# A change to a kernel

A Trainium2 kernel in raw Bass. Each change is traced through the code before it is run; then its result is given, and at the end why.

## The inputs

From the reference program:

~~~python
kernel_name = 'mk_adj_preln_d2_adj_r2_659172'
_drawn_inputs = setup_inputs
def setup_inputs(seed: int=0):
    np.random.seed(seed)
    _w = jnp.asarray
    def _rec_inputs():
        import jax
        import jax.numpy as jnp
        _gk = jax.random.key(seed)
        x = -0.0005207 + 1.001 * jax.random.normal(jax.random.fold_in(_gk, 1), (8192, 128), jnp.float32)
        _a = jax.random.bernoulli(jax.random.fold_in(_gk, 2), 0.00195312, (8192, 8192))
        _a = jnp.logical_or(_a, jnp.swapaxes(_a, -1, -2))
        _a = jnp.logical_or(_a, jnp.eye(8192, dtype=bool))
        _af = _a.astype(jnp.float32)
        adj = _af
        return (x, adj)
    x, adj = _rec_inputs()
    def _L0_gnn_setup():
        import jax, jax.numpy as jnp
        import numpy as np
        N = 4096
        D = 128
        ALPHA = 0.2
        NEG_INF = -9000000000000000.0
        key = jax.random.key(seed)
        k1, k2, k3, k4, k5, k6 = jax.random.split(key, 6)
        inputs = jax.random.normal(k1, (N, D), dtype=jnp.float32)
        adj = (jax.random.uniform(k2, (N, N)) < 32.0 / N).astype(jnp.float32)
        adj = jnp.maximum(adj, jnp.eye(N, dtype=jnp.float32))
        cmt_weight = jax.random.uniform(k3, (N, 1), dtype=jnp.float32)
        W = jax.random.normal(k4, (D, D), dtype=jnp.float32) * (1.0 / np.sqrt(D))
        a1 = jax.random.normal(k5, (D, 1), dtype=jnp.float32) * 0.1
        a2 = jax.random.normal(k6, (D, 1), dtype=jnp.float32) * 0.1
        return {'inputs': inputs, 'adj': adj, 'cmt_weight': cmt_weight, 'W': W, 'a1': a1, 'a2': a2}
    _L0_gnn_all = _L0_gnn_setup()
    _L0_gnn_in = {k: v for k, v in _L0_gnn_all.items() if k in ('cmt_weight', 'W', 'a1', 'a2')}
    del _L0_gnn_all
    def _L1_gnn_setup():
        import jax, jax.numpy as jnp
        import numpy as np
        N = 10000
        D = 128
        F = 128
        K = F // 8
        key = jax.random.key(seed)
        k1, k2, k3, k4, k5 = jax.random.split(key, 5)
        h = jax.random.normal(k1, (N, D), dtype=jnp.float32)
        adj = jax.random.uniform(k2, (N, N), dtype=jnp.float32)
        W1 = jax.random.normal(k3, (D, K), dtype=jnp.float32) * 0.05
        W2 = jax.random.normal(k4, (K, D, F), dtype=jnp.float32) * 0.05
        b = jax.random.normal(k5, (K, F), dtype=jnp.float32) * 0.05
        return {'h': h, 'adj': adj, 'W1': W1, 'W2': W2, 'b': b}
    _L1_gnn_all = _L1_gnn_setup()
    _L1_gnn_in = {k: v for k, v in _L1_gnn_all.items() if k in ('W1', 'W2', 'b')}
    del _L1_gnn_all
    return {'x': x, 'adj': adj, 'L0_gnn_cmt_weight': _L0_gnn_in['cmt_weight'], 'L0_gnn_W': _L0_gnn_in['W'], 'L0_gnn_a1': _L0_gnn_in['a1'], 'L0_gnn_a2': _L0_gnn_in['a2'], 'L1_gnn_W1': _L1_gnn_in['W1'], 'L1_gnn_W2': _L1_gnn_in['W2'], 'L1_gnn_b': _L1_gnn_in['b']}
def setup_inputs(seed=0):
    import zlib
    import numpy as np
    out = dict(_drawn_inputs(seed))
    spreads = {}
    factors = {'L0_gnn_a1': 6.427, 'L1_gnn_b': 6.357}
    for name, (base, spread) in spreads.items():
        noise = np.random.default_rng([zlib.crc32(name.encode()), seed]).standard_normal(out[name].shape)
        drawn = base * np.exp(spread * noise) if base else spread * noise
        out[name] = jnp.asarray(drawn.astype(out[name].dtype))
    for name, factor in factors.items():
        out[name] = (out[name] * factor).astype(out[name].dtype)
    return out
~~~

## The kernel

This version passes the check below. Parts that the changes do not touch are left out, as marked.

~~~python
from contextlib import ExitStack
import concourse.bass as bass
from concourse import mybir
FP32 = mybir.dt.float32
BF16 = mybir.dt.bfloat16
FP32R = mybir.dt.float32r
U8 = mybir.dt.uint8
U32 = mybir.dt.uint32
ALU = mybir.AluOpType
ACT = mybir.ActivationFunctionType
AX = mybir.AxisListType
EPS = 1e-5
SLOPE = 0.2
EDGE = 64.0
def build(nc, x, adj, W, a1, a2, W1, W2, b, out):
    N, D = x.shape
    K = W1.shape[1]
    P = 128
    T = 8
    BLK = P * T
    NB = N // BLK
    NT = NB * T
    C = T // 2
    HB = 512
    IT = NB // 2
    HT = T // 2
    assert NB == T and BLK == 2 * HB and D == P
# ... lines 28 to 37 stand in the diff
    credit_d = nc.dram_tensor("credit_d", [1, P], FP32).ap()
    ctx = ExitStack()
    with ctx:
        def sb(name, shape, dt=FP32):
            return ctx.enter_context(nc.sbuf_tensor(name, shape, dt))
        def bank(name):
            return ctx.enter_context(nc.psum_tensor(name, [P, HB], FP32))
        def sem(name):
            return ctx.enter_context(nc.semaphore(name))
        adj_sb = sb("adj_sb", [P, 4, HT * BLK])
        wh_mask = sb("wh_mask", [P, NT * (D + 2) + BLK * T // 2])
        mt = sb("mt", [P, 2, Y, BLK])
        msgs_at = nc.sbuf_base - 4 * (NT * (D + 2) + BLK * T // 2 + C * BLK)
        msgs = nc.alloc_sbuf_tensor_at("msgs", [P, NT, 2, D], FP32R, offset=msgs_at)
        mask32 = sb("mask32", [P, 2, 2, BLK], FP32R)
        p_sb = sb("p_sb", [P, 4, BLK])
        prod = sb("prod", [P, K, D])
        zb = sb("zb", [P, 2, BLK])
        ut = sb("ut", [P, T, D + 1])
        small = sb("small", [P, HB + D])
# ... lines 58 to 60 left out
        ident = sb("ident", [P, P])
# ... lines 62 to 65 left out
        xt = sb("xt", [P, T, D])
# ... lines 67 to 77 left out
        bcol = sb("bcol", [P, NT])
        qcol = sb("qcol", [P, NT])
        zcol = sb("zcol", [P, NT])
# ... lines 81 to 85 left out
        hsum = sb("hsum", [P, 2 * NB])
        hsum1 = sb("hsum1", [P, 1])
        whsum = sb("whsum", [P, D])
        den = sb("den", [P, T])
        empty = sb("empty", [P, T])
        rden = sb("rden", [P, T])
        whx = wh_mask[:, 0:NT * (D + 2)].rearrange("p (n f) -> p n f", f=D + 2)
        wh = whx[:, :, 0:D]
        fcol = whx[:, :, D:D + 2]
        w_sb = wx_sb[:, 0:D]
        wa = wx_sb[:, D:D + 2]
# ... lines 97 to 107 stand in the diff
        hT4 = p_sb[:, 2, :].rearrange("p (s n) -> p s n", s=2)
        stat8 = p_sb[:, 3, 0:NT * 6].rearrange("p (t s) -> p t s", s=6)
        mv8 = p_sb[:, 3, NT * 6:NT * 8].rearrange("p (t s) -> p t s", s=2)
        std8 = p_sb[:, 3, NT * 8:NT * 9]
        rstd8 = p_sb[:, 3, NT * 9:NT * 10]
        masks = adj_sb[:, :, :].rearrange("p s n -> p (s n)").bitcast(U8)\
            .rearrange("p (s i y n b) -> p s i y n b", s=4, i=2, y=Y, b=4)
        masks_w = adj_sb[:, :, :].rearrange("p s n -> p (s n)")\
# ... lines 116 to 123 stand in the diff
        hw_ps = [bank("hw_ps0"), bank("hw_ps1")]
        u_ps = ot_ps[2]
        h_ps = bank("h_ps")
        zbf = zb[:, :, :].rearrange("p s n -> p (s n)")
        acc_ps = [*mt_ps, *ot_ps[0:2]]
        y_ps = [*hw_ps, u_ps, h_ps]
        ROW = D + 1
        GROUPS = [(0, 3), (3, 6), (6, 8)]
        NODE = h_ps[:, D:D + K]
        BIAS = h_ps[:, D + K:D + K + D]
        par_in = sem("par_in")
        w2_in = sem("w2_in")
        x_in = [sem(f"x_in{i}") for i in range(NB)]
        consts = sem("consts")
        setup_pe = sem("setup_pe")
        setup_act = sem("setup_act")
# ... lines 140 to 152 left out
        z0_copied = sem("z0_copied")
        z_stored = sem("z_stored")
        zb_in = sem("zb_in")
        adj_in = [sem(f"adj_in{q}") for q in range(4)]
# ... lines 157 to 166 left out
        xt_in = sem("xt_in")
# ... lines 168 to 196 left out
        out_stored = sem("out_stored")
# ... lines 198 to 206 left out
        def dve_count(first, t, ib):
            return sum(on_dve(first, v, h) for v in range(NT) for h in range(2) if (v, h) <= (t, ib))
        def act_count(first, t, ib):
            return sum(not on_dve(first, v, h) for v in range(NT) for h in range(2) if (v, h) <= (t, ib))
        first_dve = dve_count(True, NT, 0)
        first_act = act_count(True, NT, 0)
        def ends_block(jg):
            return isinstance(jg, int) and jg == IT - 1
        def attention_loop(eng, turn, start_block=None, end_block=None, alone=False):
            def one_block(ib, finish, last):
# ... lines 217 to 219 left out
                    turn(ib * IT, ib, 0, finish, False)
                with eng.Fori(1 if alone or not finish else 0, IT - 1) as jg:
                    turn(ib * IT + jg, ib, jg, finish, False)
                turn(ib * IT + IT - 1, ib, IT - 1, finish, last)
                if end_block:
                    end_block(ib)
            one_block(0, False, False)
            with eng.Fori(0, NB - 2) as before:
                one_block(before + 1, True, False)
            one_block(NB - 1, True, True)
        @block.sync
# ... lines 231 to 238 stand in the diff
                n = 2 * i + p
                block = maskT_d[bass.ds(2 * jg + p, 1), bass.ds(ib, 1), :, :, :, :]
                sp.wait_ge(squared, n + 1)
                sp.sem_inc(past_sp, 1)
                for a in range(A):
                    sp.dma_start(block[:, :, :, :, a, :].rearrange("j i y (x s) w -> (j i s) (y x) w", s=SQ),
                                 sq[a * SQ:(a + 1) * SQ, :, :]).then_inc(sq_stored, 16)
                sp.wait_ge(sq_stored, 16 * A * (n + 1))
                sp.sem_inc(past_sp, 1)
                sp.wait_ge(p_ready, READY + T * (n - 1))
                sp.sem_inc(past_sp, 1)
                sp.dma_start(mt[:, p, :, :], block.rearrange("j i y p a w -> (j i p) y (a w)")).then_inc(mt_in[p], 16)
            def turn(i, ib, jg, finish, last):
                for p in range(2):
# ... lines 253 to 262 stand in the diff
                        turn_back(i - 1, ib - 1, IT - 1, p)
            attention_loop(sp, turn, alone=True)
            for p in range(2):
                turn_back(NB * IT - 1, NB - 1, IT - 1, p)
            for q in range(4):
                sp.wait_ge(adj_cast[q], NB * IT)
            def load_messages(s):
                sp.dma_start(msgs[:, s * T:(s + 1) * T, :, :].rearrange("p n c f -> p (n c f)").bitcast(FP32),
                             msg_d[:, s * T:(s + 1) * T, :].rearrange("p n f -> p (n f)").bitcast(FP32))\
                  .then_inc(msgs_in[s], 16)
            def load_masks(ii, s):
                q = s % 4
                if isinstance(ii, int) and s >= 4:
                    sp.wait_ge(conv_dve, dve_count(True, (s - 3) * T - 1, 1))
                    sp.wait_ge(conv_act, act_count(True, (s - 3) * T - 1, 1))
                elif not isinstance(ii, int):
                    sp.wait_ge(conv_dve, first_dve + (ii - 1) * NT + (s - 3) * T)
                    sp.sem_inc(past_sp, 1)
                    done = act_count(True, (s + 5) * T - 1, 1) if s < 4 else first_act + (s - 3) * T
                    sp.wait_ge(conv_act, (ii - 1) * NT + done)
                    sp.sem_inc(past_sp, 1)
                sp.dma_start(masks_w[:, q, :, :],
                             maskT_d[s, bass.ds(2 * ii, 2), :, :, :, :].rearrange("i y p a w -> p (i y) (a w)"))\
                  .then_inc(masks_in[q], 16)
            def load_kept(ii):
                sp.wait_ge(out_ready, ii * 4 + 4)
                sp.dma_start(keeps[:, :, :], keep_d[:, bass.ds(2 * T * ii, 2 * T), :]).then_inc(keeps_in, 16)
            for s in range(4):
                load_masks(0, s)
            for r in range(4):
                sp.wait_ge(p_used[r], 4 * NB * IT)
            for s in range(NB - 1):
                sp.wait_ge(kept, (s + 1) * T + 2)
# ... lines 296 to 299 left out
            with sp.Fori(0, NB // 2 - 1) as before:
                for s in range(NB):
                    load_masks(before + 1, s)
                sp.wait_ge(kept, NT + 2)
                load_kept(before + 1)
        @block.gpsimd
        def _(pool):
            pool.sem_inc(prod_read, 1)
            pool.sem_inc(kept, 1)
            pool.memset(ident[:, :], 0.0).then_inc(consts, 1)
            pool.memset(ident16[:, :], 0.0).then_inc(consts, 1)
            pool.wait_ge(consts, 2)
            for m in (ident, ident16):
# ... lines 313 to 321 left out
            def confirm(p, count):
                pool.wait_ge(msg_out[p], 16 * count)
                pool.wait_ge(keep_out[p], 16 * count)
                pool.sem_inc(kept, 1)
# ... lines 326 to 333 left out
            def finish_tile(p, u, m):
# ... lines 335 to 340 left out
                pool.sem_inc(past_pool, 1)
                pool.tensor_copy(high, msg32[:, :]).then_inc(cut_step, 1)
                pool.wait_ge(cut_step, 2 * m + 1)
                pool.tensor_tensor(low, msg32[:, :], high.bitcast(FP32), ALU.subtract).then_inc(cut_step, 1)
                pool.wait_ge(cut_step, 2 * m + 2)
                pool.sem_inc(past_pool, 1)
                pool.dma_start(msg_d[:, bass.ds(m, 1), :].bitcast(FP32), msg[:, p:p + 1, :].bitcast(FP32))\
                    .then_inc(msg_out[p], 16)
                pool.wait_ge(node_copied, 2 * m + 3)
                pool.wait_ge(xn_done, m + 1)
                pool.sem_inc(past_pool, 1)
# ... lines 352 to 358 stand in the diff
            for i in range(2, NB):
                rows = wh[:, T * i:T * (i + 1), :]
                pool.tensor_tensor(rows, rows, bcol[:, T * i:T * (i + 1)].unsqueeze(2).to_broadcast([P, T, D]),
                                   ALU.mult).then_inc(wh_scaled2, 1)
            pool.wait_ge(z_stored, 16)
            def start_block(ib, last):
                if not last:
                    if not (isinstance(ib, int) and ib == 0):
                        pool.wait_ge(zb_in, 16 * ib)
                    pool.wait_ge(p_ready, READY + T * NB * ib)
                    load_z(ib + 1)
            def finish_block(ib):
                with pool.Fori(0, IT) as jg:
                    for p in range(2):
                        u = ib * IT + jg
# ... lines 374 to 381 left out
            pool.wait_ge(sq_stored, 16 * A * NB * NB)
            for mi in range(T):
# ... lines 384 to 386 left out
                else:
                    pool.wait_ge(keep_out[1 - p], 16 * (u + 1))
                    pool.sem_inc(kept, 1)
# ... lines 390 to 401 left out
            pool.sem_inc(kept, 1)
        @block.scalar
        def _(act):
            act.dma_start(w_sb[:, :], W).then_inc(par_in, 16)
            act.dma_start(a12[:, 0:1], a1).then_inc(par_in, 16)
            act.dma_start(a12[:, 1:2], a2).then_inc(par_in, 16)
            act.dma_start(b_sb[:, :], b).then_inc(par_in, 16)
            act.dma_start(wcat[:, K * D:K * D + K], W1).then_inc(par_in, 16)
            act.sem_inc(node_copied, 1)
            act.sem_inc(hw_scaled[0], 1)
            act.sem_inc(hw_scaled[1], 1)
            act.wait_ge(setup_pe, 2)
            act.activation(tr_sb[:, :], u_ps[:, 0:D], ACT.Copy).then_inc(setup_act, 1)
            act.activation(w1T, u_ps[0:K, D:2 * D], ACT.Copy).then_inc(setup_act, 1)
            act.wait_ge(setup_pe, 4)
            act.activation(wa[:, :], h_ps[:, 0:2], ACT.Copy).then_inc(setup_act, 1)
            act.activation(wcat[:, K * D + K:], h_ps[:, D:2 * D], ACT.Copy).then_inc(setup_act, 1)
            act.wait_ge(consts, 7)
            act.sem_inc(out_stored, 32)
            def deviation(i):
                act.wait_ge(mv8_done, i + 1)
                act.activation(std8[:, T * i:T * (i + 1)], mv8[:, T * i:T * (i + 1), 1], ACT.Sqrt, bias=eps[:, :])\
                   .then_inc(std8_done, 1)
            def project(i):
                for g in range(2):
                    act.wait_ge(xnT_done, 2 * i + g + 1)
                    if i:
                        act.wait_ge(wh_done, 3 * (i - 1) + 2 + g)
                    act.activation(hT4[:, g, :], mt_ps[g][:, :], ACT.Relu,
                                   accum_out=hsum[:, 2 * i + g:2 * i + g + 1]).then_inc(hT_done, 1)
                for g, (t0, t1) in enumerate(GROUPS):
                    act.wait_ge(wh_done, 3 * i + g + 1)
# ... lines 434 to 440 stand in the diff
                ins = act.activation(m8[:, t:t + HT // 2, :].rearrange("p t n -> p (t n)"),
                                     adj_sb[:, q, part * (HT // 2) * BLK:(part + 1) * (HT // 2) * BLK], ACT.Copy,
                                     scale=EDGE)
                if part == 1:
                    ins.then_inc(adj_cast[q], 1)
            deviation(0)
            for i in range(NB):
                if i + 1 < NB:
                    deviation(i + 1)
                project(i)
                if 1 <= i <= 4:
                    cast((i - 1) // 2, (i - 1) % 2, 1)
            for q in (2, 3):
                for part in range(2):
                    cast(q, part, 1)
            act.wait_ge(setup_dve, 13)
            act.activation(zcol[:, :], zcol[:, :], ACT.Exp, scale=1.0 - SLOPE).then_inc(setup_act, 1)
            act.activation(qcol[:, :], fcol[:, :, 1], ACT.Exp, bias=shifts[:, 1:2], scale=SLOPE - 1.0)\
               .then_inc(setup_act, 1)
# ... lines 460 to 473 stand in the diff
            def finish_tile(k, p, u, m, t, pb, relu_done=False):
                if k == 1:
                    act.wait_ge(mv_done, m + 2)
                    act.activation(std[:, :], mv[:, 1:2], ACT.Sqrt, bias=eps[:, :]).then_inc(std_done, 1)
                if k == 2:
                    if not relu_done:
                        relu_h(m)
                    act.wait_ge(node_done, m + 1)
                    act.activation(node[:, :], NODE, ACT.Copy).then_inc(node_copied, 1)
                    act.wait_ge(kept, m + 1)
                    act.activation(keep[:, p, D:2 * D], BIAS, ACT.Copy).then_inc(node_copied, 1)
                    act.wait_ge(node_copied, 2 * m + 3)
                    act.wait_ge(prod_read, m + 1)
                if k >= 2:
                    for g in ((0, 1) if k == 2 else (2, 3)):
                        act.wait_ge(hw_done, 4 * m + g + 1)
                        for j in range(4):
                            head = 4 * g + j
                            ins = act.activation(prod[:, head, :], hw_ps[g % 2][:, j * D:(j + 1) * D], ACT.Copy,
                                                 scale=node[:, head:head + 1])
# ... lines 494 to 501 stand in the diff
                    act.wait_ge(den_read, ib)
                for h, (t0, t1) in enumerate(GROUPS):
                    if h < 2:
                        act.wait_ge(ot_done, 2 * ib + h + 1)
                    else:
                        act.wait_ge(p_used[3], 4 * IT * (ib + 1))
                    act.activation(ut[:, t0:t1, :].rearrange("p t f -> p (t f)"),
                                   ot_ps[h][:, 0:(t1 - t0) * ROW], ACT.Copy).then_inc(ot_copied, 1)
            def turn(i, ib, jg, finish, last):
                for p in range(2):
                    n = 2 * i + p
                    for k in range(C):
                        if ends_block(jg) and p == 1 and k == 2:
                            load_xt(ib)
                        if ends_block(jg) and p == 1 and k == 3:
                            copy_sums(ib)
                        if k < 2 and not last:
                            for part in range(2):
                                cast(2 * p + k, part, i + 2)
                        if finish:
                            u = i - IT
                            finish_tile(k, p, u, 2 * u + p, 2 * jg + p, ib - 1)
            attention_loop(act, turn)
            def convert(ii, first, t):
                s, r = t // T, t % 2
                for ib in range(2):
                    if not on_dve(first, t, ib):
# ... lines 529 to 535 stand in the diff
                act.wait_ge(y_turned, 4 * ii + 4)
                act.activation(yT[:, 2 * ib * HB:(2 * ib + 1) * HB], acc_ps[2 * ib][:, :], ACT.Copy, scale=1.0 / EDGE)\
# ... lines 538 to 545 stand in the diff
                mi, at = t // PERIOD, t % PERIOD
                if mi < T:
                    m = (NB - 1) * T + mi
                    u, p = (NB - 1) * IT + mi // 2, mi % 2
                    if at == 0:
                        finish_tile(1, p, u, m, mi, NB - 1)
                    elif at == 3:
                        relu_h(m)
                    elif at == 4:
                        finish_tile(2, p, u, m, mi, NB - 1, True)
                    elif at == 6:
                        finish_tile(3, p, u, m, mi, NB - 1)
                if t >= 2:
                    convert(0, True, t)
            act.wait_ge(prod_read, NT + 1)
            with act.Fori(1, NB // 2) as ii:
                for t in range(NT):
                    convert(ii, False, t)
                    if t == 0:
                        take_bank(ii - 1, 0)
                        take_bank(ii - 1, 1)
                    if t in (10, 16):
                        store_out(ii - 1, t == 16)
            for h in range(2):
                take_bank(NB // 2 - 1, h)
            for h in range(2):
                store_out(NB // 2 - 1, h)
            act.wait_ge(out_stored, 16 * NB + 32)
        @block.tensor
        def _(pe):
            pe.sem_inc(hps_done, 1)
            pe.sem_inc(y_turned, 4)
            def idle_run(count):
                for _ in range(count):
                    pe.matmul(hw_ps[0][:, :], zeros16[:, :], zeros16[:, :].unsqueeze(1).to_broadcast([P, 4, P]),
                              start=True, stop=True)
            pe.wait_ge(consts, 7)
            idle_run(24)
            pe.wait_ge(par_in, 80)
            pe.transpose(u_ps[:, 0:D], w_sb[:, :], ident[:, :]).then_inc(setup_pe, 1)
            pe.transpose(u_ps[0:K, D:2 * D], wcat[:, K * D:K * D + K], ident[:, :]).then_inc(setup_pe, 1)
            pe.wait_ge(setup_act, 2)
            pe.matmul(h_ps[:, 0:2], tr_sb[:, :], a12[:, :], start=True, stop=True).then_inc(setup_pe, 1)
            pe.matmul(h_ps[:, D:2 * D], w1T, b_sb[:, :], start=True, stop=True).then_inc(setup_pe, 1)
            pe.wait_ge(setup_act, 4)
            def turn_x(i, g):
# ... lines 592 to 594 left out
                for j in range(4):
                    ins = pe.transpose(mt_ps[g][:, j * D:(j + 1) * D], xn8[:, i % 2, 4 * g + j, :], ident[:, :])
                ins.then_inc(xnT_done, 1)
            def project(i):
                for g, (t0, t1) in enumerate(GROUPS):
                    if i:
                        pe.wait_ge(wh_copied, 3 * (i - 1) + g + 1)
                    for t in range(t0, t1):
# ... lines 603 to 605 left out
                        if t == t1 - 1:
# ... lines 607 to 617 left out
            pe.wait_ge(hT_done, 2 * NB)
            pe.wait_ge(setup_dve, 4)
            pe.transpose(h_ps[0:2, 0:P], ext[:, :], ident[:, :]).then_inc(setup_pe, 1)
            pe.wait_ge(setup_dve, 6)
            pe.matmul(h_ps[:, HB // 2:HB // 2 + 2], ones[0:2, :], extd[:, :], start=True, stop=True)\
              .then_inc(setup_pe, 1)
            pe.wait_ge(setup_act, 5)
            for t in range(T):
                ins = pe.matmul(hw_ps[t // 4][:, t % 4 * P:(t % 4 + 1) * P], zcol[:, t:t + 1].to_broadcast([P, P]),
                                ident[:, :], start=True, stop=True)
                if t % 4 == 3:
# ... lines 629 to 634 stand in the diff
                    pe.matmul(h_ps[:, D:D + K + D], hT[:, :], wcat[:, K * D:], start=True, stop=True)\
                      .then_inc(node_done, 1)
                if k >= 2:
                    for g in ((0, 1) if k == 2 else (2, 3)):
                        pe.wait_ge(hw_scaled[g % 2], 2 * m + g // 2 + 1)
                        pe.matmul(hw_ps[g % 2][:, :], hT[:, :], wcat[:, g * HB:(g + 1) * HB], start=True, stop=True)\
                          .then_inc(hw_done, 1)
            def finish_turn_h(m):
                pe.wait_ge(xn_done, m + 1)
                pe.wait_ge(node_copied, 2 * m + 1)
                pe.transpose(h_ps[:, 0:D], xn[:, :], ident[:, :]).then_inc(hps_done, 1)
# ... lines 646 to 652 left out
            def turn(i, ib, jg, finish, last):
                if not finish and not (isinstance(jg, int) and jg == 0):
                    pe.wait_ge(wh_scaled2, NB - 2)
                for p in range(2):
                    n = 2 * i + p
                    m = 2 * (i - IT) + p
                    for k in range(C):
                        for b_ in range(2):
                            r = 2 * (k % 2) + b_
                            pe.wait_ge(p_ready, READY + 2 * (C * n + k) + b_ + 1)
                            end = ends_block(jg) and p == 1 and k == C - 1 and b_ == 1
                            rows = whx[:, bass.ds((2 * jg + p) * T + 2 * k + b_, 1), 0:ROW].rearrange("p t f -> p (t f)")
# ... lines 665 to 671 stand in the diff
                            if finish and k == 2 and b_ == 0:
                                finish_turn_h(m)
                        if finish:
                            finish_tile(k, m, ib - 1)
            attention_loop(pe, turn, start_block)
            def turn_result(ii):
                pe.wait_ge(y_act, 2 * ii + 2)
                pe.wait_ge(y_dve, 2 * ii + 2)
                pe.wait_ge(out_ready, 4 * ii + 4)
# ... lines 681 to 687 stand in the diff
                    s, r = t // T, t % 2
                    if s == NB - 1:
                        pe.wait_ge(cut_step, 2 * t + 2)
                    elif t % T == 0:
                        pe.wait_ge(msgs_in[s], 16)
                    for ib in range(2):
                        if t == 0 and not first:
                            pe.wait_ge(y_act, 2 * (ii - 1) + ib + 1)
                            pe.wait_ge(y_dve, 2 * (ii - 1) + ib + 1)
                        if first and on_dve(first, t, ib):
                            pe.wait_ge(conv_dve, dve_count(True, t, ib))
                        elif first:
                            pe.wait_ge(conv_act, act_count(True, t, ib))
                        elif on_dve(first, t, ib):
                            pe.wait_ge(conv_dve, first_dve + (ii - 1) * NT + t + 1)
                        else:
                            pe.wait_ge(conv_act, first_act + (ii - 1) * NT + t + 1)
                        pe.sem_inc(past_pe, 1)
                        for c in range(2):
                            for h in range(2):
                                ins = pe.matmul(acc_ps[2 * ib + h][:, :], msgs[:, t, c, :],
                                                mask32[:, r, ib, h * HB:(h + 1) * HB],
                                                start=t == 0 and c == 0, stop=t == NT - 1 and c == 1)
# ... lines 711 to 728 left out
        def _(dve):
            dve.sem_inc(mv_done, 1)
            dve.sem_inc(out_ready, 4)
            dve.sem_inc(p_ready, READY)
            def statistics(i):
                dve.wait_ge(x_in[i], 16 * Y)
                for n in range(T * i, T * (i + 1)):
                    ins = dve.bn_stats(stat8[:, n, :], wh[:, n, :])
# ... lines 737 to 741 left out
            def norm(i):
# ... lines 743 to 747 left out
                for t in range(T):
                    n = T * i + t
                    ins = dve.tensor_scalar(xn8[:, i % 2, t, :], wh[:, n, :], mv8[:, n, 0:1], rstd8[:, n:n + 1],
# ... lines 751 to 757 left out
            def turn_squares(n, p, count):
                for h in range(2):
                    dve.wait_ge(adj_cast[2 * p + h], count)
                if not (isinstance(n, int) and n == 0):
                    dve.wait_ge(sq_stored, 16 * A * n)
                dve.transpose(sq_t, m8w).then_inc(squared, 1)
            turn_squares(0, 0, 1)
            dve.wait_ge(wh_copied, 3 * NB)
            dve.sem_inc(setup_dve, 1)
# ... lines 767 to 770 left out
            dve.wait_ge(setup_pe, 5)
            dve.tensor_reduce(ext2[:, :], h_ps[0:2, 0:P], AX.X, ALU.max).then_inc(setup_dve, 1)
            dve.wait_ge(setup_dve, 5)
            dve.tensor_scalar(extd[:, :], ident[0:2, 0:2], ext2[:, 0:1], None, ALU.mult).then_inc(setup_dve, 1)
            dve.wait_ge(setup_pe, 6)
            dve.tensor_copy(gmm[:, :], h_ps[:, HB // 2:HB // 2 + 2]).then_inc(setup_dve, 1)
# ... lines 777 to 782 left out
            dve.tensor_scalar(zcol[:, :], fcol[:, :, 0], gmm[:, 0:1], shifts[:, 2:3], ALU.add, ALU.min)\
               .then_inc(setup_dve, 1)
            dve.tensor_scalar(hrep[:, :], ones[:, :], hsum1[:, :], None, ALU.mult).then_inc(setup_dve, 1)
            dve.wait_ge(setup_act, 7)
            for i in range(2):
                rows = wh[:, T * i:T * (i + 1), :]
                dve.tensor_tensor(rows, rows, bcol[:, T * i:T * (i + 1)].unsqueeze(2).to_broadcast([P, T, D]),
                                  ALU.mult).then_inc(wh_scaled, 1)
            dve.tensor_copy(whx[:, :, D], bcol[:, :]).then_inc(wh_scaled, 1)
            dve.wait_ge(setup_act, 7)
            def finish_tile(k, p, u, m, t, pb):
                x1 = keep[:, p, 0:D]
                if k == 0:
                    dve.wait_ge(den_read, pb + 1)
                    dve.scalar_tensor_tensor(att[:, :], whsum[:, :], empty[:, bass.ds(t, 1)],
                                             ut[:, bass.ds(t, 1), 0:D].rearrange("p t f -> p (t f)"),
                                             ALU.mult, ALU.add).then_inc(u_read, 1)
                elif k == 1:
                    dve.wait_ge(u_read, m + 1)
# ... lines 802 to 808 stand in the diff
                    dve.wait_ge(x1_step, 3 * m + 2)
                    dve.bn_stats(stat[:, :], x1).then_inc(x1_step, 1)
                    dve.wait_ge(x1_step, 3 * m + 3)
                    dve.sem_inc(past_dve, 1)
                    dve.bn_aggr(mv[:, :], stat[:, :]).then_inc(mv_done, 1)
                elif k == 2:
                    dve.wait_ge(std_done, m + 1)
                    dve.reciprocal(rstd[:, :], std[:, :]).then_inc(rstd_done, 1)
                    dve.wait_ge(rstd_done, m + 1)
                    dve.wait_ge(hps_done, m + 1)
                    dve.tensor_scalar(xn[:, :], x1, mv[:, 0:1], rstd[:, :], ALU.subtract, ALU.mult)\
                       .then_inc(xn_done, 1)
            def weigh(n, i, ib, p, k, b_, tile):
# ... lines 822 to 828 stand in the diff
                    n = 2 * i + p
                    u = i - IT
                    for k in range(C):
                        tile = (2 * jg + p) * T + 2 * k
                        if k == 0 and not (last and p == 1):
                            turn_squares(n + 1, 1 - p, i + 1 + p)
                        if k == 0:
                            dve.wait_ge(mt_in[p], 16 * (i + 1))
                        weighed = p == 0 and k == 0 and isinstance(jg, int) and jg == 0
                        if not weighed:
                            weigh(n, i, ib, p, k, 0, tile)
                        if finish and k < 3:
                            finish_tile(k, p, u, 2 * u + p, 2 * jg + p, ib - 1)
                        if not weighed:
                            weigh(n, i, ib, p, k, 1, tile)
            def start_weights(ib):
                if isinstance(ib, int) and ib == 0:
                    dve.wait_ge(z0_copied, 2)
                else:
                    dve.wait_ge(zb_in, 16 * ib)
                dve.wait_ge(mt_in[0], 16 * (IT * ib + 1))
                for b_ in range(2):
                    weigh(NB * ib, IT * ib, ib, 0, 0, b_, 0)
            def convert(ii, first, t):
                s, r = t // T, t % 2
                for ib in range(2):
                    if on_dve(first, t, ib):
# ... lines 856 to 862 stand in the diff
                    start_weights(ib + 1)
                else:
                    for t in range(2):
                        convert(0, True, t)
                dve.wait_ge(ot_copied, 3 * ib + 3)
                dve.tensor_scalar(empty[:, :], ut[:, :, D], 0.0, None, ALU.is_equal).then_inc(den_step, 1)
                dve.wait_ge(den_step, 2 * ib + 1)
                dve.scalar_tensor_tensor(den[:, :], empty[:, :], float(N), ut[:, :, D], ALU.mult, ALU.add)\
                   .then_inc(den_step, 1)
                dve.wait_ge(den_step, 2 * ib + 2)
                dve.reciprocal(rden[:, :], den[:, :]).then_inc(den_read, 1)
            start_weights(0)
            attention_loop(dve, turn, None, end_block, alone=True)
            def take_bank(ii, ib):
                h = 2 * ib + 1
                dve.wait_ge(conv_used[1][ib], (ii + 1) * (NT // 2))
                dve.wait_ge(y_turned, 4 * ii + 4)
                dve.tensor_scalar(yT[:, h * HB:(h + 1) * HB], acc_ps[h][:, :], 1.0 / EDGE, None, ALU.mult)\
                   .then_inc(y_dve, 1)
            def add_rows(ii, g):
                rows = outs[:, 4 * g:4 * g + 4, :]
                if g == 0:
                    dve.wait_ge(keeps_in, 16 * (ii + 1))
                    dve.wait_ge(out_stored, 32 * ii + 32)
                dve.wait_ge(y_turned, 4 * ii + g + 5)
                dve.tensor_tensor(rows, y_ps[g][:, :].rearrange("p (n f) -> p n f", f=D),
                                  keeps[:, 4 * g:4 * g + 4, D:2 * D], ALU.add).then_inc(y_step, 1)
                dve.wait_ge(y_step, 4 * ii + g + 1)
                dve.scalar_tensor_tensor(rows, rows, 0.0, keeps[:, 4 * g:4 * g + 4, 0:D], ALU.max, ALU.add)\
                   .then_inc(out_ready, 1)
            def finish_last(mi, steps):
                for k in steps:
                    finish_tile(k, mi % 2, (NB - 1) * IT + mi // 2, (NB - 1) * T + mi, mi, NB - 1)
            finish_last(0, (0, 1))
            for t in range(NT):
                mi, at = t // PERIOD, t % PERIOD
                if at == 1 and mi < T:
                    finish_last(mi, (2,))
# ... lines 901 to 904 left out
            dve.wait_ge(prod_read, NT + 1)
            with dve.Fori(1, NB // 2) as ii:
                for t in range(NT):
# ... lines 908 to 917 left out
_INS = ["x", "adj", "L0_gnn_W", "L0_gnn_a1", "L0_gnn_a2", "L1_gnn_W1", "L1_gnn_W2", "L1_gnn_b"]
def kernel(**inputs):
# ... lines 920 to 924 left out
    for name in _INS:
        a = _np.ascontiguousarray(inputs[name])
        arrays[f"in_{name}_dram"] = a
        args.append(nc.dram_tensor(f"in_{name}_dram", a.shape, mybir.dt.from_np(a.dtype), kind="ExternalInput").ap())
    shape = inputs["x"].shape
    args.append(nc.dram_tensor("out_0_dram", shape, FP32, kind="ExternalOutput").ap())
# ... lines 931 to 933 left out
~~~

## The check

Each version is built for the chip and then run in the instruction-level simulator with its race detector on. The run must end, and the outputs must be finite and agree with the reference within bounds. A version can fail by a data race, a semaphore race, a deadlock, NaN or inf, wrong values, a read of memory that it has not written, or a refusal by the build. The simulator fills memory that was never written with NaN and refuses most reads of bytes that still belong to an earlier tile.

## Change 1, to the kernel above

~~~diff
--- before.py
+++ after.py
@@ -28,10 +28,10 @@
     SQ = 32
     A = P // SQ
     Y = T // 4
-    adj_v = adj.rearrange("(i y p b) n -> i p y b n", y=Y, p=P, b=4)
-    x_v = x.rearrange("(i y p b) f -> i p y (b f)", y=Y, p=P, b=4)
-    out_v = out.rearrange("(i y p b) f -> i p y (b f)", y=Y, p=P, b=4)
-    zrow_d = nc.dram_tensor("zrow_d", [NB, P, T], FP32).ap()
+    adj_v = adj.rearrange("(i t r a) n -> i a r t n", t=T, r=SQ, a=A)
+    x_v = x.rearrange("(i y p b) f -> i y p b f", y=Y, p=P, b=4)
+    out_v = out.rearrange("(i y p b) f -> i y p b f", y=Y, p=P, b=4)
+    zrow_d = nc.dram_tensor("zrow_d", [NT, P], FP32).ap()
     maskT_d = nc.dram_tensor("maskT_d", [NB, NB, Y, P, A, T * SQ], FP32).ap()
     msg_d = nc.dram_tensor("msg_d", [P, NT, 2 * D], FP32R).ap()
     keep_d = nc.dram_tensor("keep_d", [P, NT, 2 * D], FP32).ap()
@@ -97,11 +97,12 @@
         m8 = wh_mask[:, NT * (D + 2):NT * (D + 2) + BLK * T // 4].bitcast(U8).rearrange("p (t n) -> p t n", t=T)
         m8w = wh_mask[:, NT * (D + 2):NT * (D + 2) + BLK * T // 4].rearrange("p (t c s) -> p t c s", t=T, s=SQ)
         sq = wh_mask[:, NT * (D + 2) + BLK * T // 4:].rearrange("p (c w) -> p c w", w=T * SQ)
-        sq_t = wh_mask[:, NT * (D + 2) + BLK * T // 4:].rearrange("p (c r t) -> p t c r", t=T, r=SQ)
+        sq_t = wh_mask[:, NT * (D + 2) + BLK * T // 4:].rearrange("p (c t r) -> p t c r", t=T, r=SQ)
         mtb = mt[:, :, :, :].rearrange("p s y n -> p (s y n)").bitcast(U8)\
             .rearrange("p (s y n b) -> p s y n b", s=2, y=Y, b=4)
         tr_sb = small[:, 0:D]
         hrep = small[:, D:2 * D]
+        zT = small[0:NT, 2 * D:3 * D]
         b_sb = small[0:K, 3 * D:4 * D]
         w1T = small[0:K, HB:HB + D]
         xn8 = p_sb[:, 0:2, :].rearrange("p s (t f) -> p s t f", f=D)
@@ -116,8 +117,6 @@
             .rearrange("p (s i w) -> p s i w", s=4, w=BLK)
         keeps = p_sb[:, :, :].rearrange("p s (n f) -> p (s n) f", f=2 * D)
         yT = prod[:, :, :].rearrange("p k f -> p (k f)")
-        yT_t = yT.rearrange("p (i c t) -> p i t c", i=2, t=T)
-        p_t = p_sb[:, :, :].rearrange("p s (c t) -> p s t c", t=T)
         outs = zb[:, :, :].rearrange("p s (n f) -> p (s n) f", f=D)
         mt_ps = [bank("mt_ps0"), bank("mt_ps1")]
         ot_ps = [bank("ot_ps0"), bank("ot_ps1"), bank("ot_ps2")]
@@ -231,8 +230,7 @@
         def _(sp):
             for i in range(NB):
                 for y in range(Y):
-                    sp.dma_start(wh[:, i * T + 4 * y:i * T + 4 * (y + 1), :],
-                                 x_v[i, :, y, :].rearrange("p (b f) -> p b f", f=D)).then_inc(x_in[i], 16)
+                    sp.dma_start(wh[:, i * T + y:(i + 1) * T:Y, :], x_v[i, y]).then_inc(x_in[i], 16)
             sp.dma_start(wcat[:, 0:K * D].rearrange("c (k f) -> c k f", f=D),
                          W2.rearrange("k c f -> c k f")).then_inc(w2_in, 16)
             def turn_back(i, ib, jg, p):
@@ -253,10 +251,11 @@
                     for h in range(2):
                         q = 2 * p + h
                         sp.wait_ge(adj_cast[q], i)
-                        sp.dma_start(adj_sb[:, q, :].rearrange("p (b n) -> p b n", n=BLK),
-                                     adj_v[bass.ds(ib, 1), :, h, :, bass.ds((2 * jg + p) * BLK, BLK)]
-                                     .rearrange("i p b n -> (i p) b n"))\
-                          .then_inc(adj_in[q], 16)
+                        for a in range(A):
+                            sp.dma_start(adj_sb[a * SQ:(a + 1) * SQ, q, :].rearrange("r (t n) -> r t n", n=BLK),
+                                         adj_v[bass.ds(ib, 1), a, :, h * HT:(h + 1) * HT,
+                                               bass.ds((2 * jg + p) * BLK, BLK)].rearrange("i r t n -> (i r) t n"))\
+                              .then_inc(adj_in[q], 16)
                     if not isinstance(jg, int) or jg > 0:
                         turn_back(i - 1, ib, jg - 1, p)
                     elif not (isinstance(ib, int) and ib == 0):
@@ -352,7 +351,7 @@
                 pool.dma_start(keep_d[:, bass.ds(m, 1), :], keep[:, p:p + 1, :]).then_inc(keep_out[p], 16)
             def load_z(ib):
                 pool.dma_start(zbf[:, bass.ds((ib % 2) * BLK, BLK)],
-                               zrow_d[bass.ds(ib, 1), :, :].rearrange("i p t -> (i p t)").partition_broadcast(P))\
+                               zrow_d[bass.ds(ib * T, T), :].rearrange("t p -> (t p)").partition_broadcast(P))\
                     .then_inc(zb_in, 16)
             pool.wait_ge(wh_copied, 3 * NB)
             pool.wait_ge(setup_act, 7)
@@ -434,7 +433,7 @@
                     act.activation(whx[:, T * i + t0:T * i + t1, :].rearrange("p t f -> p (t f)"),
                                    ot_ps[g][:, 0:(t1 - t0) * (D + 2)], ACT.Copy).then_inc(wh_copied, 1)
             def cast(q, part, count):
-                act.wait_ge(adj_in[q], 16 * count)
+                act.wait_ge(adj_in[q], 16 * A * count)
                 if part == 0 and q % 2 == 0 and not (q == 0 and isinstance(count, int) and count == 1):
                     act.wait_ge(squared, 2 * (count - 1) + q // 2)
                 t = q % 2 * HT + part * (HT // 2)
@@ -460,14 +459,13 @@
             act.activation(bcol[:, :], fcol[:, :, 1], ACT.Exp, bias=shifts[:, 0:1]).then_inc(setup_act, 1)
             for h in range(2):
                 act.wait_ge(z0_done, h + 1)
-                act.activation(zb[:, 0, :].rearrange("p (c t) -> p t c", t=T)[:, h * 4:(h + 1) * 4, :],
-                               hw_ps[h][:, :].rearrange("p (t c) -> p t c", t=4), ACT.Copy).then_inc(z0_copied, 1)
+                act.activation(zbf[:, h * HB:(h + 1) * HB], hw_ps[h][:, :], ACT.Copy).then_inc(z0_copied, 1)
             act.activation(std[:, :], eps[:, :], ACT.Sqrt)
-            act.wait_ge(setup_act, 7)
-            act.wait_ge(setup_pe, 7)
+            act.wait_ge(setup_pe, 8)
             act.activation(whsum[:, :], h_ps[:, 0:D], ACT.Copy).then_inc(setup_act, 1)
-            act.dma_start(zrow_d.rearrange("i p t -> p i t"), zcol[:, :].rearrange("p (i t) -> p i t", t=T))\
-                .then_inc(z_stored, 16)
+            act.activation(zT[:, :], h_ps[0:NT, D:D + P], ACT.Copy).then_inc(setup_act, 1)
+            act.wait_ge(setup_act, 9)
+            act.dma_start(zrow_d, zT[:, :]).then_inc(z_stored, 16)
             def relu_h(m):
                 act.wait_ge(hps_done, m + 2)
                 act.activation(hT[:, :], h_ps[:, 0:D], ACT.Relu).then_inc(h_done, 1)
@@ -494,8 +492,8 @@
                         ins.then_inc(hw_scaled[g % 2], 1)
             def load_xt(pb):
                 act.wait_ge(mv_done, T * pb + 1)
-                act.dma_start(xt[:, :, :].rearrange("p (y b) f -> p y (b f)", y=Y),
-                              x_v[bass.ds(pb, 1)].rearrange("i p y w -> (i p) y w")).then_inc(xt_in, 16)
+                for y in range(Y):
+                    act.dma_start(xt[:, y:T:Y, :], x_v[bass.ds(pb, 1), y].rearrange("i p b f -> (i p) b f")).then_inc(xt_in, 16)
             def copy_sums(ib):
                 if not (isinstance(ib, int) and ib == 0):
                     act.wait_ge(u_read, T * ib)
@@ -529,7 +527,7 @@
                         act.wait_ge(masks_in[s % 4], 16 * (ii * (NB // 4) + s // 4 + 1))
                         if not (first and t < 2):
                             act.wait_ge(conv_used[r][ib], ii * (NT // 2) + t // 2)
-                        act.activation(mask32[:, r, ib, :], masks[:, s % 4, ib, t % T // 4, :, t % 4], ACT.Copy)\
+                        act.activation(mask32[:, r, ib, :], masks[:, s % 4, ib, t % Y, :, t % T // Y], ACT.Copy)\
                            .then_inc(conv_act, 1)
             def take_bank(ii, ib):
                 act.wait_ge(conv_used[1][ib], (ii + 1) * (NT // 2))
@@ -538,8 +536,9 @@
                    .then_inc(y_act, 1)
             def store_out(ii, h):
                 act.wait_ge(out_ready, 4 * ii + 2 * h + 6)
-                act.dma_start(out_v[bass.ds(2 * ii + h, 1)].rearrange("i p y w -> (i p) y w"),
-                              outs[:, h * T:(h + 1) * T, :].rearrange("p (y b) f -> p y (b f)", y=Y)).then_inc(out_stored, 16)
+                for y in range(Y):
+                    act.dma_start(out_v[bass.ds(2 * ii + h, 1), y].rearrange("i p b f -> (i p) b f"),
+                                  outs[:, h * T + y:(h + 1) * T:Y, :]).then_inc(out_stored, 16)
             for t in range(2):
                 convert(0, True, t)
             for t in range(NT):
@@ -629,6 +628,7 @@
                     ins.then_inc(z0_done, 1)
             pe.wait_ge(setup_dve, 13)
             pe.matmul(h_ps[:, 0:D], hrep[:, :], w_sb[:, :], start=True, stop=True).then_inc(setup_pe, 1)
+            pe.transpose(h_ps[0:NT, D:D + P], zcol[:, :], ident[:, :]).then_inc(setup_pe, 1)
             def finish_tile(k, m, pb):
                 if k == 2:
                     pe.wait_ge(h_done, m + 1)
@@ -665,7 +665,7 @@
                             for h, (t0, t1) in enumerate(GROUPS):
                                 for t in range(t0, t1):
                                     ins = pe.matmul(ot_ps[h][:, (t - t0) * ROW:(t - t0 + 1) * ROW],
-                                                    p_t[:, r, t, :], rows, start=False, stop=end and t == t1 - 1)
+                                                    p_sb[:, r, t * P:(t + 1) * P], rows, start=False, stop=end and t == t1 - 1)
                                 if end and h < 2:
                                     ins.then_inc(ot_done, 1)
                             ins.then_inc(p_used[r], 1)
@@ -681,7 +681,7 @@
                 for g in range(4):
                     for j in range(4):
                         ins = pe.transpose(y_ps[g][:, j * P:(j + 1) * P],
-                                           yT_t[:, g // 2, 4 * (g % 2) + j, :], ident[:, :])
+                                           yT[:, (4 * g + j) * P:(4 * g + j + 1) * P], ident[:, :])
                     ins.then_inc(y_turned, 1)
             def gather(ii, first):
                 for t in range(NT):
@@ -802,7 +802,7 @@
                     dve.tensor_scalar(att[:, :], att[:, :], rden[:, bass.ds(t, 1)], 0.0, ALU.mult, ALU.max)\
                        .then_inc(x1_step, 1)
                     dve.wait_ge(x1_step, 3 * m + 1)
-                    dve.wait_ge(xt_in, 16 * (pb + 1))
+                    dve.wait_ge(xt_in, 16 * Y * (pb + 1))
                     dve.wait_ge(kept, m + 1)
                     dve.tensor_tensor(x1, att[:, :], xt[:, bass.ds(t, 1), :].rearrange("p t f -> p (t f)"), ALU.add)\
                        .then_inc(x1_step, 1)
@@ -822,7 +822,7 @@
                 r = 2 * (k % 2) + b_
                 dve.wait_ge(p_used[r], 4 * i + 2 * p + k // 2)
                 dve.scalar_tensor_tensor(p_sb[:, r, :], zbf[:, bass.ds((ib % 2) * BLK, BLK)],
-                                         qcol[:, bass.ds(tile + b_, 1)], mtb[:, p, k // 2, :, 2 * (k % 2) + b_],
+                                         qcol[:, bass.ds(tile + b_, 1)], mtb[:, p, b_, :, k],
                                          ALU.max, ALU.mult).then_inc(p_ready, 1)
             def turn(i, ib, jg, finish, last):
                 for p in range(2):
@@ -856,7 +856,7 @@
                         dve.wait_ge(masks_in[s % 4], 16 * (ii * (NB // 4) + s // 4 + 1))
                         if not (first and t < 2):
                             dve.wait_ge(conv_used[r][ib], ii * (NT // 2) + t // 2)
-                        dve.tensor_copy(mask32[:, r, ib, :], masks[:, s % 4, ib, t % T // 4, :, t % 4])\
+                        dve.tensor_copy(mask32[:, r, ib, :], masks[:, s % 4, ib, t % Y, :, t % T // Y])\
                            .then_inc(conv_dve, 1)
             def end_block(ib):
                 if not (isinstance(ib, int) and ib == NB - 1):
~~~

### Trace

1. The hunks in order.
- `adj_v`, `x_v`, `out_v`, `zrow_d`: DRAM views and the z scratch shape.
- `sq_t`: storage (c r t) becomes (c t r). `zT` is new, in `small`. `yT_t` and `p_t` are dropped.
- SP x loads: strided tiles of `wh`, semaphore `x_in`.
- SP adj loads: A=4 DMAs per slot, semaphore `adj_in`.
- `load_z`: row slices of `zrow_d`.
- `cast`: waits 16·A·count.
- ACT: z0 copy is contiguous, plus an extra copy to `zT`, `setup_pe` 8 and `setup_act` 9.
- `load_xt`: Y=2 DMAs on `xt_in`.
- `store_out`: Y DMAs on `out_stored`.
- `convert` on ACT and DVE: mask byte index. `weigh`: mask byte index.
- PE: new transpose into `h_ps`; contiguous `p_sb` and `yT` operands.
- DVE: `xt_in` wait becomes 16·Y·(pb+1).

2. Is the node order consistent? `wh[:, i*T + y:(i + 1) * T:Y, :]` receives `x_v[i, y]`, so node y·512+4p+b sits in tile 2b+y, partition p. For adjacency, row t·128+4r+a goes to partition 32a+r, slot t. The 32-by-32 transpose puts it at flat position 256a+32t+r after `(c t r)`. That row has y=t//4, p=32(t%4)+r, b=a. Its tile times 128 plus p is 256a+128(t//4)+32(t%4)+r, the same number. First row: 0. Row 1023: t=7, r=31, a=3 gives 768+224+31=1023. Target order is tile·128+p, which `p_sb[:, r, t * P:(t + 1) * P]` expects.

3. Source bytes: a word holds four columns b, and y is a separate index. Tile 2k+b_ needs y=b_, b=k, which is `mtb[:, p, b_, :, k]`. For t=13 in `convert`, t%8=5 gives y=1, b=2; `t % Y`=1 and `t % T // Y`=2. They agree.

4. z order: `zT` is the transpose of `zcol` [128,64], so [64,128], row = tile. `zrow_d[bass.ds(ib * T, T), :]` flattens to tile·128+p. The first block is copied from `hw_ps[h]`, whose columns are t·128+p, into `zbf[:, h*HB:...]`. Consistent.

5. Is the new PE transpose ordered? `h_ps[0:NT, D:D+P]` is 64 partitions, fp32, columns 128..255. PE has already waited for `setup_act` 5, which follows the Exp writing `zcol`, and for `setup_act` 4, by which ACT had read the old h_ps columns. ACT waits `setup_pe` 8 (both PE results) before touching the bank, so it does not read beside a PE write. `zT` uses columns 256..383 of `small`; `hrep` ends at 256 and `b_sb` starts at 384. The DMA waits `setup_act` 9, the count after bcol 7, whsum 8, zT 9. `z_stored` still gets 16 and Pool waits 16. Closed. A later PE overwrite of `h_ps` depends on `den_read`, hence on `ot_copied`, which follows the zT copy in ACT's FIFO.

6. `adj_in`: each load now adds 4·16=64. Turn 0 reaches 64 with count 1; turn 1 is issued after `sp.wait_ge(adj_cast[q], i)` with i=1, so 128 belongs to count 2; the last turn, i=31, gives 2048 = 16·4·32. Every wait takes all increments issued so far. Closed.

7. `x_in[i]`: two DMAs, 32, DVE waits 16·Y=32. `xt_in`: 32 per block, wait 32·(pb+1); the next load is behind `mv_done`, T·pb+1, which comes after the previous block's reads of `xt`. Closed.

8. `store_out`: does `out_stored` still match? The new lines issue, `for y in range(Y)`, one DMA each with `.then_inc(out_stored, 16)`. One store_out adds 32 and one ii (h=0 and 1) adds 64. ACT first adds 32. The readers are unchanged by the diff: `dve.wait_ge(out_stored, 32 * ii + 32)` in `add_rows`, and `act.wait_ge(out_stored, 16 * NB + 32)` at the end.

Before the change each ii added 32: ii=1 waited for 64 = 32+32, all stores of ii=0; the end was 160 = 32+4·32. After it:
- ii=0: wait 32, the initial increment. Nothing stored yet.
- ii=1: wait 64, while the stores of ii=0 bring the value to 96.
- ii=2: wait 96, while the stores of ii=0 and 1 bring it to 160. The stores of ii=0 alone can satisfy it.
- ii=3: wait 128 of up to 224.
- end: wait 160 of 288.

9. Is the wait for 64 nevertheless determined? In the ACT loop with ii=1, `store_out(0, 0)` is issued at t=10 and `store_out(0, 1)` at t=16. Between them ACT waits on `out_ready` 8 and conversion semaphores, none of which counts completion of the h=0 DMAs. Four DMAs may therefore be in flight on one semaphore. The 32 units needed beyond the initial 32 can come from h=0,y=0 and h=0,y=1, or from one of each h, or from partial increments of all four. The Trainium skill's DMA page says that completion is not FIFO per issuing engine, and that two DMAs in flight sharing one semaphore let a lower threshold pass before an earlier one has landed. So the same queue does not settle which increments meet it.

10. Could another chain order them? `add_rows(1, 0)` writes `outs[:, 0:4]`, which the h=0 stores read. It also waits `keeps_in` and `y_turned`; `keeps_in` follows `out_ready`, `kept` and a different DMA, and `y_turned` follows `y_act`, `y_dve` and `out_ready`. No printed one of these counts completion of an output store. Rows 8..15, written at g=2 and 3, are read by the h=1 stores and have no other completion wait either. A data race on `outs` goes with the semaphore fault. Even if the h=0 DMAs were taken as finishing first, the h=1 stores would be uncovered. Lines 908 to 917, which place `add_rows`, are left out, but `out_stored` is waited on only as quoted in the printed code, and the previous version needed no other wait.

11. Remaining places: `yT[:, (4 * g + j) * P:...]` spans 0..2047 for g,j up to 3, equal to the old i and t selection under tile order. `outs[:, h*T + y:(h+1)*T:Y, :]` has four tiles to match `x_v`-style b=4. No operand there looks illegal, and no wait exceeds its total.

12. Ranking: data layout and the adjusted counts hold. The fault certain from the code is `out_stored`: increments doubled, thresholds kept. It is first met at the wait for 64 in `add_rows(1, 0)`, before the first conflicting write to `outs`. That wait can be met by different sets of DMA increments, which is a semaphore race; the data race on `outs` is its consequence. A real run's timing would probably give right values, so the forecast is the race detector reporting the semaphore first, with the data race as the close alternative.

Verdict before the run: it fails with a semaphore race (chance of passing: 4 in 100).

### Result

The version failed with a semaphore race.

~~~text
SemaphoreRace: DVE (I-9371) waits for semaphore $196 out_stored >= 64, which can be met by Activation (I-2935) (incremented it to 48), Activation (I-2940) (incremented it to 64) and also by Activation (I-2974) (incremented it to 80), Activation (I-2979) (incremented it to 96): on hardware the wait may pass after either.
~~~

## Trying a fix

Steps 8 to 12 found this fault. DVE's `out_stored >= 64` is the wait of `add_rows(1, 0)`; the four increments to 48, 64, 80 and 96 are the four DMAs of ii=0. Both thresholds must scale by `Y`: `32 * Y * ii + 32`, and 288 at the end.

~~~diff
--- before.py
+++ after.py
@@ -570,5 +570,5 @@
             for h in range(2):
                 store_out(NB // 2 - 1, h)
-            act.wait_ge(out_stored, 16 * NB + 32)
+            act.wait_ge(out_stored, 16 * Y * NB + 32)
         @block.tensor
         def _(pe):
@@ -884,5 +884,5 @@
                 if g == 0:
                     dve.wait_ge(keeps_in, 16 * (ii + 1))
-                    dve.wait_ge(out_stored, 32 * ii + 32)
+                    dve.wait_ge(out_stored, 32 * Y * ii + 32)
                 dve.wait_ge(y_turned, 4 * ii + g + 5)
                 dve.tensor_tensor(rows, y_ps[g][:, :].rearrange("p (n f) -> p n f", f=D),
~~~

The waits become 32, 96, 160 and 224, and 288 at the end, each the full total of the stores before it, and the later stores wait on `out_ready`, which `add_rows` raises after its wait, so no later increment can stand in. The old 64 already needed both stores of ii=0 in the version before the change, so the new 96 adds no cycle. The thresholds stay within the total. What remains is a second fault in the layout or in `zT`, which the first stop could have hidden; the trace makes that unlikely. Chance of passing: 88 in 100.

The patched version passed the check.

The run confirms that with 96 for group 1 and 288 at the end the race detector finds nothing on `out_stored`, and the outputs agree with the reference; the patched version was not run on a chip. The patch cures the fault. It keeps the split stores and the new layout, and gives up none of the overlap that the kernel had before the change. The printed code shows no other place to mend.

## Why change 1 failed

A partial count on a shared semaphore proves no particular DMA landed when an increment that the wait leaves out is ordered neither after the wait nor after the increments that it counts. That either DMA's increments can fill the partial count is in the message and on the Trainium skill's DMA page.

Before the change one DMA per `store_out` made 32 + 32 = 64 the full total of the start value and group 0. The stores of group 1 wait on `out_ready`, which `add_rows` raises after that wait, so their increments could not stand in.

On a chip, DVE may overwrite `outs` while a store still reads it, so harm is possible (not run).

The trace in hindsight. Steps 8 and 9 decided it, and the result settles that the wait for 64 is ambiguous. Step 10's data race on `outs` was not reported; the patched version's waits take the full count, so it does not have that race. Step 10 rested partly on left-out lines for the placing of `add_rows`, and step 12's remark that a real run would probably give right values is a guess (not run). The patched version keeps the new layout, the `zT` path and the `adj_in` and `xt_in` counts, and its pass supports steps 2 to 7.

To carry over. When one DMA is split into several that each increment the same semaphore, recount that semaphore's initial increment, every wait on it and its final wait together, including those outside the changed lines.
